# A change to a kernel

A Trainium2 kernel in raw Bass. Each change is traced through the code before it is run; then its result is given, and at the end why.

## The inputs

The reference program's inputs, by name, type and shape:

~~~text
x: float32 [8, 256, 256]
ctx_1024: float32 [8, 256, 256]
mask_BxS2_ff1: float32 [8, 256]
g_xattn: float32 [2]
g_ffn: float32 [2]
L0_ffn_Wg: float32 [256, 16]
L0_ffn_bg: float32 [16]
L0_ffn_W1: float32 [16, 256, 1024]
L0_ffn_b1: float32 [16, 1024]
L0_ffn_W2: float32 [16, 1024, 256]
L0_ffn_b2: float32 [16, 256]
L1_xattn_wq: float32 [256, 256]
L1_xattn_wk: float32 [256, 256]
L1_xattn_wv: float32 [256, 256]
L1_xattn_ln_gamma: float32 [256]
L1_xattn_ln_beta: float32 [256]
L1_xattn_dense_w: float32 [256, 256]
L1_xattn_dense_b: float32 [256]
L1_ffn_rn_g: float32 [256]
L1_ffn_rn_b: float32 [256]
L1_ffn_router_w: float32 [8, 256]
L1_ffn_router_b: float32 [8]
L1_ffn_ln_g: float32 [8, 256]
L1_ffn_ln_b: float32 [8, 256]
L1_ffn_w1: float32 [8, 256, 1024]
L1_ffn_b1: float32 [8, 1024]
L1_ffn_w2: float32 [8, 1024, 256]
L1_ffn_b2: float32 [8, 256]
~~~

## The kernel

This version passes the check below. Parts that the changes do not touch are left out, as marked.

~~~python
from contextlib import ExitStack
import numpy as np
import concourse.bass as bass
from concourse import mybir
F32, BF16, I32 = mybir.dt.float32, mybir.dt.bfloat16, mybir.dt.int32
ACT = mybir.ActivationFunctionType
ALU = mybir.AluOpType
AX = mybir.AxisListType
P = 128
B, S, D = 8, 256, 256
NT = B * S // P
H, DH = 16, 16
# ... lines 13 to 42 left out
        if self.reg is None and self.c in SPLIT_AT:
# ... lines 44 to 46 left out
def wait(e, sem, value):
    if not isinstance(value, int):
        e.wait_ge(sem, value)
        if e.engine in TICKS:
            e.sem_inc(TICKS[e.engine], 1)
    elif value > 0:
        e.wait_ge(sem, value)
LOOP_FROM, LOOPS = 3, 2
GROUPS = ((0, 2), (2, 4), (4, 8), (8, 12), (12, 16))
# ... lines 56 to 72 left out
def attention(nc, top, a, K):
# ... lines 74 to 76 left out
    with ExitStack() as ctx:
# ... lines 78 to 124 left out
        def sync(e):
            def load(dst, src, i, s):
                t0, t1 = GROUPS[i]
                e.dma_start(dst[:, t0:t1, :], src.rearrange("b (c p) d -> p (b c) d", p=P)[:, t0:t1, :]).then_inc(s[i], 16)
# ... lines 129 to 156 left out
            def step(n):
# ... lines 158 to 168 left out
                elif n.reg is None and n.c == -1:
# ... lines 170 to 175 left out
                elif n.reg is None and n.c == 0:
                    read_heads(Unit(3))
                    load(ctx_sb, ctx_in, 4, s_cx)
                elif n.reg is None and n.c == 1:
# ... lines 180 to 317 left out
        def scalar(e):
# ... lines 319 to 379 left out
            def step(n):
# ... lines 381 to 392 left out
                elif not first:
# ... lines 394 to 415 left out
        def vector(e):
# ... lines 417 to 420 left out
            def statistics(g):
                t0, t1 = GROUPS[g]
                sl = slice(t0, t1)
                e.wait_ge(s_x[g], 16)
                for t in range(t0, t1):
                    e.bn_stats(stats[:, t, :], x_sb[:, t, :]).then_inc(s_dv, 1)
                e.wait_ge(s_dv, t0 + t1)
                for t in range(t0, t1):
                    e.bn_aggr(mv[:, t, :], stats[:, t, :]).then_inc(s_dv, 1)
                e.wait_ge(s_dv, 2 * t1)
# ... lines 431 to 461 left out
            def step(n):
# ... lines 463 to 477 left out
                elif n.reg is None and n.c == -1:
# ... lines 479 to 483 left out
                elif not (n.reg is None and n.c == 1):
# ... lines 485 to 540 left out
        def tensor(e):
# ... lines 542 to 573 left out
            def pass2(m, u):
# ... lines 575 to 580 left out
                for a in range(2):
                    h = 2 * u + a
                    for c in range(2):
# ... lines 584 to 586 left out
                        if u in SELECTED and m.selected():
                            continue
# ... lines 589 to 671 left out
PAIRS = 2 * TOK // P
LANE, LANES, MIXED = P // 4, 4, 3
SLOTS = PAIRS + MIXED
MIXED_AFTER = (12, 21, 29)
LANES_FROM = (4, 13, 22)
SEQ = [s for r in range(PAIRS) for s in [r] + [PAIRS + c for c, m in enumerate(MIXED_AFTER) if m == r]]
# ... lines 678 to 796 left out
def expert_tiles(nc, sem, pre, K, tiles, rows_dram, y_dram, table, func, cols, load, load_small, side, head, banks):
    w1, w2, s_w1, s_w2, ready = K["w1"], K["w2"], K["s_w1"], K["s_w2"], K["w_ready"]
    WR = len(s_w1)
    GR, YR = 8, 4
    AHEAD = GR - 2
    with ExitStack() as ctx:
# ... lines 803 to 819 left out
        with nc.Block(no_gpsimd_drain=True) as block:
            @block.sync
            def _(e):
# ... lines 823 to 828 left out
                def weights(n, second):
                    if ready <= n < tiles:
                        if second:
                            load(e, Unit(n), 1, w2[:, n % WR], s_w2[n % WR], lambda: wait(e, s_d, n - WR + 1))
                        else:
                            load(e, Unit(n), 0, w1[:, n % WR], s_w1[n % WR], lambda: wait(e, s_hp, 2 * (n - WR) + 2))
# ... lines 835 to 839 left out
                for n in range(tiles):
                    weights(n + (WR - 1), False)
                    weights(n + (WR - 2), True)
                    if n + 2 < tiles:
                        small(n + 2)
                    side.load_router(e, n - 4)
                e.wait_ge(s_h, 2 * tiles)
                for r in range(YR):
                    e.wait_ge(s_st[r], landed(tiles - 1 - (tiles - 1 - r) % YR, YR))
                side.load_rows(e)
            @block.tensor
            def _(e):
# ... lines 852 to 857 left out
                def up(n):
                    r = n % 2
                    wait(e, s_te, n + 1)
                    wait(e, s_w1[n % WR], landed(n, WR))
                    for j in range(NJ):
                        if j % 4 == 0:
                            wait(e, s_h, 2 * (n - 2) + j // 4 + 1)
                        for k in range(2):
                            i = e.matmul(HP[r][:, j, :], w1[:, n % WR, k, P * j:P * j + P], rT[:, r, k, :],
# ... lines 867 to 869 left out
                def down(n):
                    r = n % 2
                    wait(e, s_w2[n % WR], landed(n, WR))
                    wait(e, s_y, n - 1)
                    for j in range(NJ):
                        if j % 4 == 0:
                            wait(e, s_h, 2 * n + j // 4 + 1)
                        i = e.matmul(Y[r][:, 0:D], hT[:, r, j, :], w2[:, n % WR, j, :], start=(j == 0), stop=(j == NJ - 1))
                    i.then_inc(s_d, 1)
# ... lines 879 to 881 left out
                for n in range(tiles + 1):
                    if n < tiles:
# ... lines 884 to 886 left out
                    if n + 1 < tiles:
# ... lines 888 to 890 left out
                    if n >= 1:
                        down(n - 1)
                side.turn_router(e, states[4])
                side.tensor_tail(e, states)
                e.wait_ge(s_y, tiles - 1)
                keep_clock(e, Y[0][:], K, 4)
            @block.scalar
            def _(e):
                head.scalar(e)
                side.scalar_head(e, turned, product)
                for n in range(tiles):
# ... lines 902 to 914 left out
            def _(e):
# ... lines 916 to 930 left out
                for n in range(tiles + 1):
                    if n + 1 < tiles:
# ... lines 933 to 939 left out
            def _(e):
# ... lines 941 to 953 left out
                for n in range(tiles + 1):
                    if n + AHEAD < tiles:
# ... lines 956 to 959 left out
def mixed_tile(n):
    return SEQ[n] - PAIRS if SEQ[n] >= PAIRS else None
def entry_of(n):
    return n + sum(mixed_tile(m) is not None for m in range(n))
def last_entry(n):
    return entry_of(n) + (mixed_tile(n) is not None)
def top2_tiles(nc, sem, K, table, table2, cols, load, load_small, load_lane, load_lane_small, out, s_gt, head, banks):
    w1, w2, s_w1, s_w2, ready = K["w1"], K["w2"], K["s_w1"], K["s_w2"], K["w_ready"]
    l1, l2, s_l1, s_l2 = K["lane_up"], K["lane_down"], K["s_lane_up"], K["s_lane_down"]
    WR, tiles = len(s_w1), SLOTS
    GR, YR = 8, 4
    AHEAD = GR - 2
    with ExitStack() as ctx:
        sb = lambda n, s: ctx.enter_context(nc.sbuf_tensor("e1_" + n, s, F32))
        rows, hT = K["e1_rows"], K["e1_hidden"]
        rT = sb("rT", [P, 2, 2, P])
        col = sb("col", [P, 4, cols])
        lcol = sb("lcol", [P, LANES, 4])
        lb1, hid = K["lane_biases"], K["lane_hidden"]
        b2b = sb("b2b", [P, 4, D])
        gate = sb("gate", [P, 4, 1])
        yo = sb("yo", [P, YR, D])
        HP, Y, T = banks
        flatHP = [v[:].rearrange("p j t -> p (j t)") for v in HP]
        s_rw = [sem(f"e1_rw{i}") for i in range(GR)]
        s_in = [sem(f"e1_in{i}") for i in range(4)]
        s_b2 = [sem(f"e1_b2{i}") for i in range(4)]
        s_g = [sem(f"e1_g{i}") for i in range(4)]
        s_os = [sem(f"e1_os{i}") for i in range(YR)]
        s_t, s_te, s_hp, s_h, s_d, s_b, s_y, s_z, s_lc, s_lb, s_hb = (
            sem("e1_" + n) for n in ("t", "te", "hp", "h", "d", "b", "y", "z", "lc", "lb", "hb"))
        position = {s: n for n, s in enumerate(SEQ)}
        mixed_at = [position[PAIRS + c] for c in range(MIXED)]
        def landed(n, ring):
            return 16 * (n // ring + 1)
        def columns_landed(n):
            return 16 * sum(mixed_tile(m) is None for m in range(n % 4, n + 1, 4))
        def biases_landed(n):
            return 16 * sum(1 if mixed_tile(m) is None else LANES for m in range(n % 4, n + 1, 4))
        def stores_landed(n):
            return 16 * sum(1 if mixed_tile(m) is None else 2 for m in range(n % YR, n + 1, YR))
        def freed_up(e, r):
            if r >= WR:
                e.wait_ge(s_hp, 2 * entry_of(position[r - WR]) + 2)
        def freed_down(e, r):
            if r >= WR:
                e.wait_ge(s_d, position[r - WR] + 1)
        with nc.Block(no_gpsimd_drain=True) as block:
            @block.sync
            def _(e):
                def small(n):
                    r, c = n % 4, mixed_tile(n)
                    if n >= 4:
                        e.wait_ge(s_h, 2 * last_entry(n - 4) + 2)
                        e.wait_ge(s_te, n - 3)
                        e.wait_ge(s_b, n - 3)
                    if c is None:
                        load_small(e, Unit(SEQ[n]), col[:, r], s_in[r], b2b[:, r], s_b2[r])
                        return
                    if c >= 1:
                        e.wait_ge(s_te, mixed_at[c - 1] + 1)
                        e.wait_ge(s_hb, 2 * c)
                    for k in range(LANES):
                        lane = slice(LANE * k, LANE * k + LANE)
                        load_lane_small(e, c, k, lcol[:, k], s_lc, lb1[lane, :], s_lb, b2b[lane, r], s_b2[r])
                def weights(r, second):
                    if ready <= r < PAIRS:
                        if second:
                            load(e, Unit(r), 1, w2[:, r % WR], s_w2[r % WR], lambda: freed_down(e, r))
                        else:
                            load(e, Unit(r), 0, w1[:, r % WR], s_w1[r % WR], lambda: freed_up(e, r))
                def lane_weights(r):
                    for c in range(MIXED):
                        i = r - LANES_FROM[c]
                        if 0 <= i < 2 * LANES:
                            if c == 0 and i == 0:
                                K["lanes_known"](e)
                            k, second = i % LANES, i // LANES
                            if c >= 1 and second:
                                e.wait_ge(s_d, mixed_at[c - 1] + 1)
                            elif c >= 1:
                                e.wait_ge(s_hp, 2 * entry_of(mixed_at[c - 1]) + 2)
                            load_lane(e, c, k, second, (l2 if second else l1)[k], (s_l2 if second else s_l1)[k])
                head.sync(e)
                small(0)
                small(1)
                head.gates(e)
                load(e, Unit(1), 0, w1[:, 1], s_w1[1], lambda: e.wait_ge(s_rw[0], 16))
                load(e, Unit(1), 1, w2[:, 1], s_w2[1], lambda: None)
                e.wait_ge(K["s_kept"], 32 * (NT // GT))
# ... lines 1050 to 1056 stand in the diff
                        lane_weights(SEQ[n])
                for r in range(YR):
                    e.wait_ge(s_os[r], stores_landed(tiles - 1 - (tiles - 1 - r) % YR))
            @block.tensor
            def _(e):
                def turn_rows(n):
                    wait(e, s_rw[n % GR], landed(n, GR))
                    wait(e, s_te, n - 1)
                    for k in range(2):
                        i = e.transpose(T[n % 2][:, P * k:P * k + P], rows[:, n % GR, P * k:P * k + P], K["identf"][:])
                    i.then_inc(s_t, 1)
                def up(n):
                    r, s, i = n % 2, SEQ[n] % WR, entry_of(n)
                    wait(e, s_te, n + 1)
                    wait(e, s_w1[s], landed(SEQ[n], WR))
                    for j in range(NJ):
                        if j == 6 and n == 0:
                            turn_rows(1)
                        if j % 4 == 0:
                            wait(e, s_h, 2 * (i - 2) + j // 4 + 1)
                        for k in range(2):
                            m = e.matmul(HP[i % 2][:, j, :], w1[:, s, k, P * j:P * j + P], rT[:, r, k, :],
                                         start=(k == 0), stop=(k == 1))
                        if j % 4 == 3:
                            m.then_inc(s_hp, 1)
                def up_lanes(n):
                    r, c, i = n % 2, mixed_tile(n), entry_of(n)
                    wait(e, s_te, n + 1)
                    for k in range(LANES):
                        e.wait_ge(s_l1[k], 16 * (c + 1))
                    for b in range(2):
                        wait(e, s_h, 2 * (i - 2) + b + 1)
                        for k in range(2):
                            for l in range(LANES):
                                lane = slice(LANE * l, LANE * l + LANE)
                                m = e.matmul(flatHP[i % 2][lane, 512 * b:512 * b + 512], rT[:, r, k, lane],
                                             l1[l][:, k, 512 * b:512 * b + 512], start=(k == 0), stop=(k == 1),
                                             skip_group_check=True)
                        m.then_inc(s_hp, 1)
                def turn_hidden(n):
                    i = last_entry(n)
                    for j in range(NJ):
                        if j % 4 == 0:
                            wait(e, s_h, 2 * (i - 1) + j // 4 + 1)
                        m = e.transpose(HP[i % 2][:, j, :], hid[:, P * j:P * j + P], K["identf"][:])
                        if j % 4 == 3:
                            m.then_inc(s_hp, 1)
                def down(n):
                    r, s, i = n % 2, SEQ[n] % WR, entry_of(n)
                    wait(e, s_w2[s], landed(SEQ[n], WR))
                    wait(e, s_b, n - 1)
                    for j in range(NJ):
                        if j % 4 == 0:
                            wait(e, s_h, 2 * i + j // 4 + 1)
                        m = e.matmul(Y[r][:, 0:D], hT[:, r, j, :], w2[:, s, j, :], start=(j == 0), stop=(j == NJ - 1))
                    m.then_inc(s_d, 1)
                def down_lanes(n):
                    r, c, i = n % 2, mixed_tile(n), last_entry(n)
                    for k in range(LANES):
                        e.wait_ge(s_l2[k], 16 * (c + 1))
                    wait(e, s_b, n - 1)
                    for j in range(NJ):
                        if j % 4 == 0:
                            wait(e, s_h, 2 * i + j // 4 + 1)
                        for l in range(LANES):
                            lane = slice(LANE * l, LANE * l + LANE)
                            m = e.matmul(Y[r][lane, 0:D], hT[:, r, j, lane], l2[l][:, j, :], start=(j == 0), stop=(j == NJ - 1),
                                         skip_group_check=True)
# ... lines 1125 to 1143 stand in the diff
                    e.wait_ge(s_t, 1)
                    e.wait_ge(s_in[0], columns_landed(0))
                    for k in range(2):
                        m = e.activation(rT[:, 0, k, :], T[0][:, P * k:P * k + P], ACT.Identity, bias=col[:, 0, NJ + 2 + k:NJ + 3 + k],
                                         scale=col[:, 0, NJ + k:NJ + k + 1])
                    m.then_inc(s_te, 1)
                head.scalar(e)
                scale_first()
                for n in range(tiles):
                    r, i = n % 2, entry_of(n)
                    if mixed_tile(n) is None:
                        e.wait_ge(s_in[n % 4], columns_landed(n))
                        wait(e, s_d, n - 1)
                        for j in range(NJ):
                            if j % 4 == 0:
                                wait(e, s_hp, 2 * i + j // 4 + 1)
                            m = e.activation(hT[:, r, j, :], HP[i % 2][:, j, :], ACT.Gelu, bias=col[:, n % 4, j:j + 1])
                            if j % 4 == 3:
                                m.then_inc(s_h, 1)
                        continue
                    for b in range(2):
                        e.wait_ge(s_hb, 2 * mixed_tile(n) + b + 1)
                        e.activation(hid[:, 512 * b:512 * b + 512], hid[:, 512 * b:512 * b + 512], ACT.Gelu).then_inc(s_h, 1)
                    wait(e, s_d, n - 1)
                    for b in range(2):
                        e.wait_ge(s_hp, 2 * (i + 1) + b + 1)
                        e.activation(hT[:, r, 4 * b:4 * b + 4, :], HP[(i + 1) % 2][:, 4 * b:4 * b + 4, :], ACT.Copy).then_inc(s_h, 1)
            @block.vector
            def _(e):
                def evac(n):
                    r, c = n % 2, mixed_tile(n)
                    wait(e, s_t, n + 1)
                    if n >= 2:
                        e.wait_ge(s_hp, 2 * entry_of(n - 2) + 2)
                    if c is None:
                        e.wait_ge(s_in[n % 4], columns_landed(n))
                        for k in range(2):
                            m = e.tensor_scalar(rT[:, r, k, :], T[r][:, P * k:P * k + P], col[:, n % 4, NJ + k:NJ + k + 1],
                                                col[:, n % 4, NJ + 2 + k:NJ + 3 + k], ALU.mult, ALU.add)
                        m.then_inc(s_te, 1)
                        return
                    e.wait_ge(s_lc, 16 * LANES * (c + 1))
                    for k in range(2):
                        for l in range(LANES):
                            m = e.tensor_scalar(rT[:, r, k, LANE * l:LANE * l + LANE],
                                                T[r][:, P * k + LANE * l:P * k + LANE * l + LANE], lcol[:, l, k:k + 1],
                                                lcol[:, l, 2 + k:3 + k], ALU.mult, ALU.add)
                    m.then_inc(s_te, 1)
                def add_biases(n):
                    c, i = mixed_tile(n), entry_of(n)
                    e.wait_ge(s_lb, 16 * LANES * (c + 1))
                    if c >= 1:
                        e.wait_ge(s_hp, 2 * last_entry(mixed_at[c - 1]) + 2)
                    for b in range(2):
                        half = slice(512 * b, 512 * b + 512)
                        e.wait_ge(s_hp, 2 * i + b + 1)
                        e.tensor_tensor(hid[:, half], flatHP[i % 2][:, half], lb1[:, half], ALU.add).then_inc(s_hb, 1)
                def result(n):
                    r = n % YR
                    wait(e, s_d, n + 1)
                    e.wait_ge(s_b2[n % 4], biases_landed(n))
                    if n >= YR:
                        e.wait_ge(s_os[r], stores_landed(n - YR))
                    e.tensor_tensor(yo[:, r], Y[n % 2][:, 0:D], b2b[:, n % 4], ALU.add).then_inc(s_b, 1)
                    e.wait_ge(s_g[n % 4], landed(n, 4))
                    e.wait_ge(s_b, n + 1)
                    e.tensor_scalar(yo[:, r], yo[:, r], gate[:, n % 4, 0:1], None, ALU.mult).then_inc(s_y, 1)
                e.memset(gate[:], 0.0).then_inc(s_z, 1)
                head.vector(e)
                evac(1)
                for n in range(tiles + 1):
                    if 1 <= n < tiles - 1:
                        evac(n + 1)
                    if n < tiles and mixed_tile(n) is not None:
                        add_biases(n)
                    if n >= 1:
                        result(n - 1)
            @block.gpsimd
            def _(e):
                outs = out.rearrange("b s d -> (b s) d")
                by = lambda n, i: bass.IndirectOffsetOnAxis(ap=table[:, SEQ[n], i:i + 1], axis=0)
# ... lines 1225 to 1234 left out
                def add_rows(n):
# ... lines 1236 to 1238 left out
                    if mixed_tile(n) is None:
# ... lines 1240 to 1243 left out
                    add_to(second(mixed_tile(n)), n)
# ... lines 1245 to 1258 left out
                for n in range(tiles + 1):
                    if n + AHEAD < tiles:
                        fetch(n + AHEAD)
                    if n + 2 < tiles:
# ... lines 1263 to 1318 left out
def switch_layer(nc, sem, a, K, before):
    gates, route = K["gates"], K["route"]
    with ExitStack() as ctx:
# ... lines 1322 to 1328 left out
        with ExitStack() as c2:
            sb2 = lambda n, s, d: c2.enter_context(nc.sbuf_tensor("b_" + n, s, d))
# ... lines 1331 to 1338 left out
            t1 = sb2("t1", [P, 8, NT], F32)
# ... lines 1340 to 1434 left out
            def route_vector(e):
# ... lines 1436 to 1439 left out
                mx, wm, pos, keep, sl, g, se = (t1[:, i, :] for i in range(7))
# ... lines 1441 to 1477 left out
class KeysValues:
# ... lines 1479 to 1509 left out
    def load_rows(self, e):
        for (t0, t1), s in zip(Y0_GROUPS, self.s_y0):
            e.dma_start(self.y0[:, t0:t1, :], self.K["y0"].rearrange("(t p) d -> p t d", p=P)[:, t0:t1, :]).then_inc(s, 16)
# ... lines 1513 to 1614 left out
    def turn(self, e, t, turned, arrived=None):
        e.wait_ge(self.s_ke, t)
        if arrived is not None:
            for i, (t0, t1) in enumerate(GROUPS):
                if t0 <= t < t1:
# ... lines 1620 to 1666 left out
    def tensor_free(self, e, tiles):
        e.wait_ge(self.s_ke, tiles)
        e.wait_ge(self.s_kr, tiles)
# ... lines 1670 to 1748 left out
def linear_attention(nc, sem, a, K, out, states):
# ... lines 1750 to 1752 left out
    with ExitStack() as ctx:
# ... lines 1754 to 1818 left out
        def pool(e):
# ... lines 1820 to 1838 left out
            def shift_logits(t0, t1):
                e.wait_ge(s_we, 3)
                e.wait_ge(s_ap, t1)
                e.tensor_tensor(xw[:, t0:t1, :], xw[:, t0:t1, :], bwr[:].unsqueeze(1).to_broadcast([P, t1 - t0, E1]), ALU.add
# ... lines 1843 to 1851 left out
            def scaled(t):
# ... lines 1853 to 1856 left out
                e.wait_ge(s_bw, 1 + sum(t >= t1 for t0, t1 in SHIFTED))
# ... lines 1858 to 1868 left out
            for i in range(END):
# ... lines 1870 to 1875 left out
                for (t0, t1), at in zip(SHIFTED, SHIFT_AT):
                    if i == at:
                        shift_logits(t0, t1)
# ... lines 1879 to 1975 left out
        def scalar(e):
            def gated(t):
                for (t0, t1), s in zip(Y0_GROUPS, s_y0):
# ... lines 1979 to 2135 left out
def top2_layer(nc, sem, a, K, out, before):
    x_sb, gates = K["x"], K["gates"]
    par, lg = K["top"]["par"], K["top"]["lg"]
    with ExitStack() as ctx:
# ... lines 2140 to 2187 left out
        K["s_lane_up"], K["s_lane_down"] = ([sem(f"d_lane_{n}{i}") for i in range(LANES)] for n in ("up", "down"))
        K["w1"], K["w2"] = K["w1"][:, 2:4], K["w2"][:, 2:4]
        K["s_w1"], K["s_w2"] = ([sem(f"d_{n}{i}") for i in range(2)] for n in ("up", "down"))
        with ExitStack() as c2:
            sb2 = lambda n, s, d=F32: c2.enter_context(nc.sbuf_tensor("d_" + n, s, d))
# ... lines 2193 to 2198 left out
            t1 = sb2("t1", [P, 12, NT])
# ... lines 2200 to 2216 left out
            spos = sb2("spos", [P, 2, NT], BF16)
            ohp = [v.rearrange("p (g q t) -> p g q t", g=NT // PG, t=PG) for v in marks]
            rhs = [sb2(f"rhs{i}", [P, NT, 3, SLOTS], BF16) for i in range(2)]
            soon = [sb2(f"soon{i}", [P, NT, 3, SOON], BF16) for i in range(2)]
            lfs, lis = sb2("lfs", [P, SOON]), sb2("lis", [P, SOON], I32)
            lf = sb2("lf", [P, 2, SLOTS])
            li = sb2("li", [P, SLOTS], I32)
            banks = tile_banks(nc, c2, "e1_")
            HP, (L, G), _ = banks
            C, F = (v[:, 0:4, :].rearrange("p a b -> p (a b)") for v in HP)
            Cv = C[:, 0:NT * E1].rearrange("p (t e) -> p t e", e=E1)
            s_cn, s_ex, s_r2, s_io = (sem("d_" + n) for n in ("cn", "ex", "r2", "io"))
            s_tab, s_oh, s_by = sem("d_tab"), sem("d_oh"), sem("d_by")
            N_IO = 15
            AT_BOTH, AT_DIFF, AT_BASE, AT_GATES = 13, 14, 29, 2
            def route_sync(e):
                before.sync(e)
                e.wait_ge(s_et, 1)
                load(e, Unit(0), 0, K["w1"][:, 0], K["s_w1"][0], lambda: None)
                load(e, Unit(0), 1, K["w2"][:, 0], K["s_w2"][0], lambda: None)
            def route_gates(e):
                e.wait_ge(s_gc, 2)
                e.dma_start(K["gate2"].rearrange("(o p) d -> o (p d)", p=P), gT[:]).then_inc(s_gt, 16)
            def route_pool(e):
                e.iota(K["top"]["iw"][:], pattern=[[-1, E1]], base=E1, channel_multiplier=0,
                       allow_small_or_imprecise_dtypes=True).then_inc(s_io, 1)
                before.pool(e)
                for dst, value in ((t8[:, 3, :], 1.0), (es[:, 1, 0:2], 1.0), (ls[:, 1, 0:LANES], 1.0),
                                   (nine[:, E1:E1 + 1], -2.0 * TOK)):
                    e.memset(dst, value).then_inc(s_io, 1)
                for dst, pattern, base, mul in ((over[:], [[LANE, 4]], 0, 0), (e8[:], [[-1, E1]], E1, 0),
                                                (sf[:], [[P, HALF], [P * HALF, 2], [0, E1 - 1]], 0, 0),
                                                (slots[:, 0:PAIRS], [[1, HALF], [HALF, 2]], 0, 0),
                                                (slots[:, PAIRS:SLOTS], [[1, MIXED]], PAIRS, 0),
                                                (lf1[:], [[1, NL], [0, E1 - 1]], 2 * TOK // LANE, 0),
                                                (part[:], [[0, NT]], 0, 1), (ttile[0][:], [[1, NT]], 0, 0), (ttile[1][:], [[1, NT]], NT, 0),
                                                (place[:], [[1, P], [0, PG]], 0, 0)):
                    e.iota(dst, pattern=pattern, base=base, channel_multiplier=mul,
                           allow_small_or_imprecise_dtypes=True).then_inc(s_io, 1)
                sh = [P, NT, E1]
                e.wait_ge(s_r2, AT_BASE)
                e.wait_ge(s_by, 1)
                e.tensor_tensor(cb[:], cs[:], t8[:, 2, :].unsqueeze(1).to_broadcast(sh), ALU.add).then_inc(s_by, 1)
                for k in range(2):
                    e.wait_ge(s_rs, k + 1)
                    list_scaled(e, soon[k], None, ttile[k][:], s_ss[1])
                e.wait_ge(K["s_kept"], 32 * (NT // GT))
                e.wait_ge(s_st, 1)
            def listed(e):
                e.wait_ge(s_tab, 1)
            def stored(e):
                e.wait_ge(s_tab, 4)
            def route_tensor(e):
                before.tensor(e)
                keep_clock(e, C, K, 14)
                e.wait_ge(s_r2, AT_BOTH)
                e.matmul(G[:, 256:256 + E1], K["onesb"][:], asum[:], start=True, stop=True).then_inc(s_cn, 1)
                prefix_counts(e, Cv, both, E1, K["tri"], K["onesb"]).then_inc(s_cn, 1)
                keep_clock(e, F, K, 36)
                for k in range(2):
                    for q in range(2):
                        e.wait_ge(s_ss[q], k + 1)
                    i = list_eight(e, F[:, 0:3 * SOON], ohp[k], soon[k], k == 0, k == 1, s_oh, NT // PG * k, lambda: None)
                i.then_inc(s_cn, 1)
                keep_clock(e, C, K, 4)
                for k in range(2):
                    for q in range(2):
                        e.wait_ge(s_sd[q], k + 1)
                    i = list_eight(e, L[:, 256:256 + 3 * SLOTS], ohp[k], rhs[k], k == 0, k == 1, s_oh, NT // PG * k, lambda: None)
                i.then_inc(s_cn, 1)
                e.wait_ge(s_od, AT_GATES)
                e.transpose(G[0:2 * NT, 0:P], gcat[:].rearrange("p o t -> p (o t)"), K["identf"][:]).then_inc(s_gc, 1)
                keep_clock(e, F, K, 2)
            def route_scalar(e):
                before.scalar(e)
                e.wait_ge(s_r2, AT_DIFF)
                e.activation(t1[:, 4, :], t1[:, 3, :], ACT.Exp).then_inc(s_ex, 1)
                e.wait_ge(s_cn, 2)
                e.activation(cs[:], Cv, ACT.Copy).then_inc(s_by, 1)
                e.wait_ge(s_io, N_IO)
# ... lines 2297 to 2302 stand in the diff
                e.wait_ge(s_gc, 1)
                e.activation(gT[:], G[0:2 * NT, 0:P], ACT.Copy).then_inc(s_gc, 1)
            def route_vector(e):
                before.vector(e)
                e.wait_ge(s_io, 1)
                c = Chain(e, s_r2)
                m1, m2, wm, dif, ed, pp = (t1[:, i, :] for i in range(6))
                tf, endt, base, one8, rest, q, key, rank, full, lq, lend, lbase, delta = (t8[:, i, :] for i in range(13))
                whole = nine[:, 0:E1]
                sh = [P, NT, E1]
                first_max(c, e, lg[:], E1, m1, w[:], wm, oh[0], iw)
                c(e.scalar_tensor_tensor(lg[:], oh[0], -3.0e38, lg[:], ALU.mult, ALU.add))
                first_max(c, e, lg[:], E1, m2, w[:], wm, oh[1], iw)
                c(e.tensor_tensor(both[:], oh[0], oh[1], ALU.add))
                with nc.allow_low_precision("counts of at most 16"):
                    c(e.tensor_reduce(asum[:], both[:].rearrange("p t e -> p e t"), axis=AX.X, op=ALU.add))
                assert c.count == AT_BOTH
                c(e.tensor_tensor(dif, m2, m1, ALU.subtract))
                assert c.count == AT_DIFF
                o = Chain(e, s_od)
                e.wait_ge(s_cn, 1)
                e.wait_ge(s_io, N_IO)
                sh8 = [P, E1, E1]
                c(e.tensor_copy(i8[:, 0, :], G[:, 256:256 + E1]))
                c(e.tensor_scalar(i8[:, 1, :], i8[:, 0, :], -P, None, ALU.bitwise_and))
                c(e.tensor_copy(whole, i8[:, 1, :]))
                c(e.tensor_reduce(left[:], nine[:], axis=AX.X, op=ALU.add, negate=True))
                c(e.tensor_tensor(rest, G[:, 256:256 + E1], whole, ALU.subtract))
                c(e.tensor_tensor(q4[:], rest.unsqueeze(2).to_broadcast([P, E1, 4]), over[:].unsqueeze(1).to_broadcast([P, E1, 4]),
                                  ALU.is_gt))
                c(e.tensor_reduce(q, q4[:], axis=AX.X, op=ALU.add))
                c(e.scalar_tensor_tensor(key, q, float(2 * E1), e8[:], ALU.mult, ALU.add))
                c(e.tensor_tensor(beat[:], key.unsqueeze(1).to_broadcast(sh8), key.unsqueeze(2).to_broadcast(sh8), ALU.is_gt))
                c(e.tensor_reduce(rank, beat[:], axis=AX.X, op=ALU.add))
                c(e.tensor_scalar(full, rank, float(P), left[:], ALU.mult, ALU.is_lt))
                c(e.scalar_tensor_tensor(tf, full, float(P), whole, ALU.mult, ALU.add))
                c(e.tensor_tensor_scan(endt, one8, tf, 0.0, ALU.mult, ALU.add))
                c(e.tensor_tensor(base, endt, tf, ALU.subtract))
                e.wait_ge(s_by, 1)
                c(e.tensor_tensor(beyond[:], cs[:], tf.unsqueeze(1).to_broadcast(sh), ALU.is_ge))
                assert c.count == AT_BASE
                c(e.tensor_tensor(sg[:], sf[:], endt[:, 0:E1 - 1].unsqueeze(1).to_broadcast([P, PAIRS, E1 - 1]),
                                  ALU.is_ge))
                c(e.tensor_reduce(es[:, 0, :], sg[:], axis=AX.X, op=ALU.add))
                c(e.tensor_tensor(es[:, 1, 2:PAIRS], es[:, 0, 2:PAIRS], es[:, 0, 0:PAIRS - 2], ALU.not_equal))
                e.tensor_copy(etab[:], es[:]).then_inc(s_et, 1)
                c(e.scalar_tensor_tensor(lq, full, 0.0, q, ALU.is_equal, ALU.mult))
                c(e.tensor_tensor_scan(lend, one8, lq, float(2 * TOK // LANE), ALU.mult, ALU.add))
                c(e.tensor_tensor(lbase, lend, lq, ALU.subtract))
                c(e.scalar_tensor_tensor(delta, lbase, float(LANE), endt, ALU.mult, ALU.subtract))
                e.wait_ge(s_by, 2)
                c(e.tensor_tensor(beyond[:], beyond[:], delta.unsqueeze(1).to_broadcast(sh), ALU.mult))
                c(e.tensor_tensor(cb[:], cb[:], beyond[:], ALU.add))
                sh2 = [P, NT, SLOTS]
                c(e.tensor_tensor(w2[:], ohs[:], cb[:].unsqueeze(1).to_broadcast([P, 2, NT, E1]), ALU.mult))
                c(e.tensor_reduce(s1[:], w2[:], axis=AX.X, op=ALU.add))
                c(e.tensor_copy(si[:], s1[:]))
                c(e.tensor_scalar(sj[:], si[:], 7, None, ALU.logical_shift_right))
                c(e.tensor_copy(stl[:], sj[:]))
                c(e.scalar_tensor_tensor(spos[:], stl[:], -float(P), s1[:], ALU.mult, ALU.add))
                def places(dst, n, k, s):
                    shape = [P, NT, n]
                    e.tensor_tensor(dst[:, :, 0, :], stl[:, k, :].unsqueeze(2).to_broadcast(shape),
                                    slots[:, 0:n].unsqueeze(1).to_broadcast(shape), ALU.is_equal).then_inc(s, 1)
                def tile_column(k):
                    e.wait_ge(s_rt, k + 1)
                    list_scaled(e, rhs[k], None, ttile[k][:], s_sd[1])
                for k in range(2):
                    places(soon[k], SOON, k, s_rs)
                for k in range(2):
                    mark_eight(e, ohp[k], spos[:, k, :], place[:], s_oh)
                places(rhs[0], SLOTS, 0, s_rt)
                e.wait_ge(s_cn, 3)
                list_tokens(c, e, table[:, 0:SOON, 0], F[:, 0:3 * SOON], SOON, lfs[:], lis[:], s_st)
                tile_column(0)
                places(rhs[1], SLOTS, 1, s_rt)
                tile_column(1)
                e.wait_ge(s_ex, 1)
                c(e.tensor_scalar(pp, ed, 1.0, None, ALU.add))
                c(e.reciprocal(pp, pp))
# ... lines 2383 to 2399 left out
def expert_weights(nc, sem, pre, K, tiles):
    ctx = ExitStack()
    K["w1"] = ctx.enter_context(nc.sbuf_tensor(pre + "up", [P, tiles, 2, FF], F32))
    K["w2"] = ctx.enter_context(nc.sbuf_tensor(pre + "down", [P, tiles, NJ, D], F32))
    K["s_w1"] = [sem(f"{pre}up{i}") for i in range(tiles)]
    K["s_w2"] = [sem(f"{pre}down{i}") for i in range(tiles)]
# ... lines 2406 to 2478 left out
~~~

## The check

Each version is built for the chip and then run in the instruction-level simulator with its race detector on. The run must end, and the outputs must be finite and agree with the reference within bounds. A version can fail by a data race, a semaphore race, a deadlock, NaN or inf, wrong values, a read of memory that it has not written, or a refusal by the build. The simulator fills memory that was never written with NaN and refuses most reads of bytes that still belong to an earlier tile.

## Change 1, to the kernel above

~~~diff
--- before.py
+++ after.py
@@ -1050,7 +1050,7 @@
                 for n in range(tiles):
                     if mixed_tile(n) is None:
                         weights(SEQ[n] + (WR - 1), False)
-                        weights(SEQ[n] + (WR - 2), True)
+                        weights(SEQ[n] + (WR - 1), True)
                     if n + 2 < tiles:
                         small(n + 2)
                     if mixed_tile(n) is None:
@@ -1125,19 +1125,21 @@
                     m.then_inc(s_d, 1)
                 head.tensor(e)
                 turn_rows(0)
-                for n in range(tiles + 1):
-                    if n < tiles and mixed_tile(n) is None:
+                for n in range(tiles):
+                    if mixed_tile(n) is None:
                         up(n)
-                    elif n < tiles:
+                    else:
                         up_lanes(n)
                     if n + 2 < tiles:
                         turn_rows(n + 2)
-                    if n >= 1 and mixed_tile(n - 1) is None:
+                    if mixed_tile(n) is not None:
                         down(n - 1)
-                    elif n >= 1:
+                        turn_hidden(n)
+                        continue
+                    if n >= 1 and mixed_tile(n - 1) is not None:
                         down_lanes(n - 1)
-                    if n < tiles and mixed_tile(n) is not None:
-                        turn_hidden(n)
+                    if n + 1 == tiles or mixed_tile(n + 1) is None:
+                        down(n)
             @block.scalar
             def _(e):
                 def scale_first():
@@ -2297,6 +2299,7 @@
                 for k in range(2):
                     e.wait_ge(s_rs, k + 1)
                     list_scaled(e, soon[k], part, None, s_ss[0])
+                e.activation(t1[:, 11, 0:1], t1[:, 4, 0:1], ACT.Gelu)
                 for k in range(2):
                     e.wait_ge(s_rt, k + 1)
                     list_scaled(e, rhs[k], part, None, s_sd[0])
~~~

### Trace

**Step 1. Hunks.**
- Hunk 1 (sync): `weights(SEQ[n] + (WR - 2), True)` becomes `WR - 1`. It touches ring `w2`, `s_w2` and the wait on `s_d`.
- Hunk 2 (tensor): `down(n)` moves from after `up(n + 1)` to the trip of `up(n)`, except before a mixed tile. It touches HP, Y, T, hT, `s_hp`, `s_d`, and the waits on `s_h` and `s_b`.
- Hunk 3 (scalar): one added Gelu, reading `t1[:, 4, 0:1]` and writing `t1[:, 11, 0:1]`, with no increment.

**Step 2. Numbers.** PAIRS = 2·2048/128 = 32 and SLOTS = 35. `MIXED_AFTER` puts mixed tiles at positions 13, 23 and 32. `K["s_w1"]` is rebuilt with two entries, so WR = 2. `ready` is set in an unseen line. Units 0 and 1 are loaded explicitly in both halves, which fits ready = 2.

**Step 3. Is every w2 tile still loaded once?** Pair trips have SEQ[n] = 0..31, so r runs 1..32. The guard `ready <= r < PAIRS` keeps 2..31. With units 0 and 1 loaded by hand, each of the 32 arrives once. Slot 0 gets 0, 2, 4, ... in order, and `landed(SEQ[n], WR)` = 16·(r//2 + 1) still matches.

**Step 4. Can an earlier w2 load overwrite weights in use?** r = 2 goes into slot 0 at trip n = 1, behind `e.wait_ge(s_d, position[r - WR] + 1)`, that is s_d ≥ 1. That increment sits on the last matmul of `down(0)`. The Trainium skill states that matmuls complete in program order, so all eight reads of slot 0 are finished. For r = 14 the wait is position[12] + 1 = 13, the `down(12)` completion. The overwrite is ordered, provided `load` calls its lambda; its body is left out.

**Step 5. Count of down calls and their order.**
- n = 0: `up(0)` with `turn_rows(1)` inside, `turn_rows(2)`, `down(0)`.
- n = 12: tile 13 is mixed, so no down.
- n = 13: `up_lanes(13)`, `turn_rows(15)`, `down(12)`, `turn_hidden(13)`, continue.
- n = 14: `up(14)`, `turn_rows(16)`, `down_lanes(13)`, `down(14)`.
- n = 22, 23, 24 and 31, 32, 33 repeat this; 33 also does `down(33)`.
- n = 34: `up(34)`, then `n + 1 == tiles` gives `down(34)`.

That is 35 increments of `s_d`, in tile order. Since `s_hp` order is up, up_lanes, turn_hidden, up as before, `entry_of` stays valid.

**Step 6. Does down(n) before up(n + 1) starve anything it needs?** `down(n)` waits for s_h ≥ 2i + 1 and 2i + 2, s_w2 and s_b ≥ n − 1. Scalar's Gelu(n) needs the `s_hp` increments of `up(n)`, already issued, the columns, and s_d ≥ n − 1 from `down(n - 2)`. s_b ≥ n − 1 means `result(n - 2)`, on vector's trip n − 1 after `evac(n)`. That evac needs `turn_rows(n)`, on tensor trip n − 2, and `up(n - 2)`. All precede `down(n)` on the tensor queue. At n = 0 the wait on s_b has value −1 and is skipped.

Vector's `evac(1)` needs `turn_rows(1)`, inside `up(0)`. `evac(2)` needs s_t ≥ 3, from `turn_rows(2)`, issued before `down(0)`. No cycle here.

**Step 7. Does the mixed tile close a cycle?** Trip 13: `up_lanes(13)` needs evac(13), done on vector trip 12, and lane weights issued during SEQ 4..11. `add_biases(13)` on vector trip 13 follows `evac(14)`, whose `turn_rows(14)` was on tensor trip 12, and s_hp ≥ 26 from `up(12)`. Vector trip 12 ends with `result(11)`, and `down(11)` ran on tensor trip 11. The Gelu on `hid` then raises s_h to 27 and 28, and `turn_hidden` (i = 14) waits for those. `down(12)` waits only for s_h 25 and 26, which come earlier on scalar. Scalar's hT copies need s_d ≥ 12, met by `down(11)`. At trip 14, `down(14)` waits for s_h 31 and 32 (i = 15). Scalar reaches that Gelu after its copies, with s_d ≥ 13. It holds.

**Step 8. Does sync now block earlier, before loads others need?** At trip 1 it waits for s_d ≥ 1 before `small(3)`. `down(0)` needs units 0 and `small(0)`, both already issued. At trip 14 it waits for s_d ≥ 13 before `small(16)`. `down(12)` comes after `up_lanes(13)` and `turn_rows(15)`, which use `small(13)` (trip 11) and rows from the pool queue. At trip 15, r = 15 waits for s_hp ≥ 32 and s_d ≥ 15. `up(14)` and `down(14)` use unit 13, loaded on trip 12, and `small(14)`, trip 12. `down_lanes(13)` uses l2 from SEQ 8..11. Under the old tensor order the earlier load would have held sync longer; here `down` moves with it. On the last trips, r = 31 (trip 33, SEQ 30) waits for position[29] + 1 = 32, the `down(31)` of trip 32. The unseen `fetch` has room: its ring of eight runs six ahead, and the row turns keep their places.

**Step 9. PSUM and hT reuse.** `down(14)` writes Y[0], last read by `result(12)`, guarded by s_b ≥ 13. `up(n + 1)` writes HP[(i+1) % 2] after waiting `s_h` of entry i − 1. At n = 14 it writes HP[1] after s_h ≥ 27, and that Gelu follows vector's read of flatHP through `s_hb`. hT[r] is rewritten only after s_d ≥ n − 1. `turn_rows(n + 2)` keeps its T guard, s_te ≥ n + 1. No group is interleaved with another in a bank by the reorder.

**Step 10. The added Gelu's input.** t1[:, 4] is written by the Exp on the same queue, and queue order alone gives no visibility. Is there a completed wait between? The `cs` Copy after Exp increments `s_by`; vector waits `e.wait_ge(s_by, 1)` before `places(soon[k], ...)` raises `s_rs`; scalar waits s_rs ≥ 2 before the Gelu. Pool's own `s_by` increment itself waits for 1, so the first is the Copy's. The Trainium skill calls ScalarE strict FIFO, and the Copy's completion therefore covers the Exp, the same reliance as one `s_h` increment for four activations. The value is finite.

**Step 11. The Gelu's output.** t1 has 12 rows, so index 11 is in bounds. Named rows are 0..5 (`range(6)`), and no printed line uses 11. Vector's printed later uses of row 4 only read it (`pp = ed + 1`). Lines 2383 to 2399, the rest of the gate arithmetic, are left out, so a late write to row 4 or 11 cannot be excluded from print. SBUF to SBUF Gelu is a form scalar already uses.

**Step 12. Forecast.** No fault follows from the printed lines. The riskiest new access is the w2 load one pair earlier, closed by `e.wait_ge(s_d, position[r - WR] + 1)` together with `down(n)` moved ahead of `up(n + 1)`. The remaining doubt is the hidden use of t1. A pass is expected.

Verdict before the run: it passes the check (chance of passing: 86 in 100).

### Result

The version failed with a data race.

~~~text
PsumBankConflict: PSUM bank conflict (core 0): PE WRITE(e1_Y0) and the earlier DVE READ(e1_Y0) both use PSUM bank 7, partitions 0-31, and nothing orders them: the earlier instruction is DVE instruction #961 and engine PE is only synchronized with DVE instructions through #960.
Prior Instruction I-13305 : DVE TensorScalarPtr out=[dt.float32@d_lf_set+35:[[70, 128], [1, 35]]] in=[dt.float32@e1_Y0_set+256:[[512, 128], [1, 35]], -65536, dt.float32@d_lf_set:[[70, 128], [1, 35]]] op0=AluOpType.mult reverse0=False op1=AluOpType.add reverse1=False apply_transpose=False is_tensor_scalar_addr=False is_scalar_tensor_tensor=True is_tensor_tensor_scan=False negate_second_output=False  update:S[d_r2]++1
Current Instruction I-10390 :  PE Matmult wait:S[e1_h]>=1 out=[dt.float32@e1_Y0_set:[[512, 128], [1, 256]]] in=[dt.float32@w0_down_set+4096:[[8192, 128], [1, 256]], dt.float32@w0_down_set:[[8192, 128], [1, 128]]] start_tensor_calc=True stop_tensor_calc=False tile_size=(128, 128) tile_position=(0, 0) 
  Fil
~~~

## Trying a fix

The message pairs PE's Matmult writing e1_Y0, 256 columns with start set and a wait for e1_h at 1, with the earlier DVE #961, reading e1_Y0 at +256 into d_lf and raising d_r2. Its tail is cut. The Matmult is the first of `down(0)`. #961 likely sits in left-out routing code; it reads `L`, the bank `Y[0]` takes over, where `route_tensor` lists the tokens. In `down(0)` the wait on `s_b` has value -1 and vanishes. Formerly `up(1)` ran first and waited for `s_te` at 2, raised by `evac(1)` after `head.vector(e)`. The changed tensor loop calls `down(0)` first and loses that order. The repair must restore it for the first `Y[0]` write; `down(1)` still follows `up(1)`, and later ones have `s_b`.

~~~diff
--- before.py
+++ after.py
@@ -1104,4 +1104,6 @@
                 def down(n):
                     r, s, i = n % 2, SEQ[n] % WR, entry_of(n)
+                    if n == 0:
+                        e.wait_ge(s_te, 2)
                     wait(e, s_w2[s], landed(SEQ[n], WR))
                     wait(e, s_b, n - 1)
~~~

Count 1 of `s_te` is `scale_first` and count 2 is `evac(1)`, behind all of `head.vector(e)` on the vector queue, so #961 precedes the write. No cycle arises: `evac(1)` needs `turn_rows(1)`, issued inside `up(0)`, and `small(1)`, issued before the loop on sync; the old order had the same wait before `down(0)`. The remaining risk is a hidden use of `t1` row 11 or a second fault in left-out lines. Chance of passing: 88 in 100.

The patched version passed the check.

The pass confirms that the wait for `s_te` at 2 supplies the missing order; the patched version was not run on a chip. The patch cures the fault and keeps every hunk. It orders slightly more than the fault needs: `down(0)` waits for `evac(1)`, though the vector engine's last read of the bank would do. Where #961 is issued remains a guess at left-out lines. The added Gelu was not tested alone.

## Why change 1 failed

The rule is the Trainium skill's, on its PSUM page: a TensorE write and a VectorE read of one bank and quadrant at the same time collide even at disjoint columns, raising an error and spoiling reads. A chip would be harmed whenever the two overlap (not run). Before the change, the wait in `up(1)` was the protection, through vector's queue order.

The trace in hindsight. Step 9 went wrong. It tested PSUM reuse only inside the loop, with `down(14)` on `Y[0]` guarded by s_b ≥ 13, and did not visit the first use of each bank. Step 6 had the key fact, "At n = 0 the wait on s_b has value −1 and is skipped", but used it only to rule out starvation. Step 12 repeats the miss: it names the earlier w2 load as the riskiest new access and passes over the earlier write of `Y[0]`.

The printed `HP, (L, G), _ = banks` beside `HP, Y, T = banks`, and `list_eight(e, L[:, 256:256 + 3 * SLOTS], ...)`, show that the full routing list lies in `Y[0]`'s bank. Asking which wait separates vector's reading of that list from `down(0)` leads to the wait that the reorder moved behind it.

Step 10's reliance on in-order completion is one the kernel already makes. The patched version keeps the added Gelu, and the check accepts it there.

To carry over. When a reorder moves a write of a PSUM bank ahead of another instruction, list the waits of that instruction and check whether one of them was the only order against another engine's earlier access to the same bank and quadrant, disjoint columns and an earlier phase's other name for the bank included.
